# A change to a kernel

A Trainium2 kernel in raw Bass. Each change is traced through the code before it is run; then its result is given, and at the end why.

## The inputs

From the reference program:

~~~python
kernel_name = 'mk_gnn_resnorm_d2_gnn_r32_3a46ba'
~~~

The reference program's inputs, by name, type and shape:

~~~text
x: float32 [50000, 160]
src: int32 [25000]
dst: int32 [25000]
edge_attr_16: float32 [25000, 16]
edge_attr_4: float32 [25000, 4]
edge_attr_64: float32 [25000, 64]
node_vec1: float32 [50000, 1]
L0_gnn_lin1_ws: float32 [64, 64]
L0_gnn_lin1_wv: float32 [32, 32]
L0_gnn_fc_w1: float32 [64, 64]
L0_gnn_fc_w2: float32 [64, 224]
L0_gnn_sc_ws: float32 [64, 96]
L0_gnn_sc_wv: float32 [32, 32]
L0_gnn_lin2_ws: float32 [96, 96]
L0_gnn_lin2_wv: float32 [128, 32]
L1_gnn_Wfc1: float32 [16, 64]
L1_gnn_Wfc2: float32 [64, 192]
L1_gnn_Wsc0: float32 [64, 64]
L1_gnn_Wsc1: float32 [32, 32]
L1_gnn_Wl1_0: float32 [64, 64]
L1_gnn_Wl1_1: float32 [32, 32]
L1_gnn_Wl2_s: float32 [96, 64]
L1_gnn_Wl2_v: float32 [96, 32]
L1_gnn_Wa: float32 [96, 1]
~~~

## The kernel

This version passes the check below. Parts that the changes do not touch are left out, as marked.

~~~python
import math
import numpy as np
import concourse.bass as bass
from concourse import mybir
from contextlib import ExitStack
F32 = mybir.dt.float32
I32 = mybir.dt.int32
ALU = mybir.AluOpType
ACT = mybir.ActivationFunctionType
P = 128
N, E = 50000, 25000
S, V = 64, 32
D = S + 3 * V
M = S + 2 * V
PAIR = 2 * P
NP = -(-E // PAIR)
T = 4
GROUP = T * P
NG = -(-N // GROUP)
N_PAD = NG * GROUP
ROWS = N_PAD + PAIR
H = 64
EPS = 1e-5
WARM = 6
LAYERS = [
    dict(R=64, W=224, SO=96, SG=96, ROW=192, cross=True),
    dict(R=16, W=192, SO=65, SG=64, ROW=162, cross=False),
]
PACK = [("fc1_0", 2 * H), ("fc1_1", 2 * H), ("fc2_0", 224), ("fc2_1", 384),
# ... lines 30 to 36 left out
PACKED = at_
def wait_count(eng, sem, n):
    if not isinstance(n, int) or n > 0:
        eng.wait_ge(sem, n)
def run_stages(eng, base, count, depth, stages, unroll=4):
    assert (count - depth) % unroll == 0
    for k in range(base, base + depth):
        for lag, f in stages:
            if k - lag >= base:
                f(k - lag, k - lag - base, (k - lag) % unroll)
    with eng.Fori(base + depth, base + count - unroll + 1, unroll) as i:
        for r in range(unroll):
            for lag, f in stages:
                f(i + (r - lag), i + (r - lag - base), (base + depth + r - lag) % unroll)
    for k in range(base + count, base + count + depth):
        for lag, f in stages:
            if k - lag < base + count:
                f(k - lag, k - lag - base, (k - lag) % unroll)
def first_of(u, ring):
    return NG + (u - NG) % ring
def landed(j, turn, ring, per=16):
    return (j - turn) * (per // ring) + per
def stored(n, turn, per=16):
    return per * len(range(turn, n, 4))
RING = 8
SHARED = 7
def shared(m):
    return isinstance(m, int) and m >= NG - SHARED
def program(nc, A, out):
    ctx = ExitStack()
    with ctx:
        def sb(name, shape, dt=F32):
            return ctx.enter_context(nc.sbuf_tensor(name, shape, dt))
        def two(name, shape, dt=F32):
            return [sb(f"{name}{u}", shape, dt) for u in range(2)] * (RING // 2)
        def four(name, shape, dt=F32):
            return [sb(f"{name}{u}", shape, dt) for u in range(4)] * (RING // 4)
        def eight(name, shape, dt=F32):
            return [sb(f"{name}{u}", shape, dt) for u in range(RING)]
        def sem(name):
            return ctx.enter_context(nc.semaphore(name))
        def sem4(name):
            return [sem(f"{name}{u}") for u in range(4)] * (RING // 4)
        def dram(name, shape):
            return nc.dram_tensor(name, shape, F32, kind="Internal").ap()
        x1_rows = dram("x1_rows", (N_PAD, D))
        base_rows = dram("base_rows", (N_PAD, D))
        table = [dram(f"table{l}", (ROWS, LAYERS[l]["ROW"])) for l in range(2)]
        ident = sb("ident", [P, P])
        weights = sb("weights", [P, PACKED])
        def packed(name, rows=P):
            return weights[0:rows, PLACE[name]]
        fc1 = [packed("fc1_0"), packed("fc1_1")]
        fc2 = [packed(f"fc2_{l}") for l in range(2)]
# ... lines 91 to 98 left out
        earlier = sb("earlier", [P, PAIR])
# ... lines 100 to 112 left out
        attrT = eight("attrT", [P, P])
# ... lines 114 to 116 left out
        hidT = two("hidT", [P, P])
        hs = two("hs", [P, 2, D + 2 * V])
        mid = two("mid", [P, 2, 352])
# ... lines 120 to 138 left out
        tab2 = [sb(f"tab{h}", [P, 2, T * 192]) for h in range(RING // 2)]
# ... lines 140 to 146 left out
        both = sb("both", [P, 2 * T, 2])
        minus_and_two = sb("minus_and_two", [P, 2, 2 * T])
        norm2 = [sb(f"norm{h}", [P, 2, 2 * T]) for h in range(RING // 2)]
        shift = [norm2[u // 2][:, 0, u % 2 * T:(u % 2 + 1) * T] for u in range(RING)]
        rstd = [norm2[u // 2][:, 1, u % 2 * T:(u % 2 + 1) * T] for u in range(RING)]
        y = four("y", [P, T, D])
        small2 = [sb(f"small{h}", [P, 4, 2, T]) for h in range(RING // 2)]
        W1 = LAYERS[1]["ROW"]
        tab1_2 = [w[:, :, 0:T * W1].rearrange("p g (t c) -> p g t c", c=W1) for w in tab2]
        tab1 = [tab1_2[u // 2][:, u % 2, :, :] for u in range(RING)]
        ps = ctx.enter_context(nc.psum_tensor("ps", [P, 8 * 512], F32))
        def bank(b, n=512):
            return ps[:, b * 512:b * 512 + n]
        xgT_ps = bank(0, 384).rearrange("p (k e) -> p k e", k=3)
        hidT_ps = bank(1)[:, 384:512]
        h_ps = bank(1, 2 * D).rearrange("p (t c) -> p t c", t=2)
        w_ps = [ps[:, 1024:2048].rearrange("p (t c) -> p t c", t=2)[:, :, 0:LAYERS[0]["W"]],
                bank(2, 2 * LAYERS[1]["W"]).rearrange("p (t c) -> p t c", t=2)]
        midT_ps = bank(4, 768).rearrange("p (k e) -> p k e", k=6)
        o_ps = [bank(6, 2 * (L["SO"] + 128)).rearrange("p (t c) -> p t c", t=2) for L in LAYERS]
        sum_ps = [bank(7, 2 * L["ROW"]).rearrange("p (t c) -> p t c", t=2) for L in LAYERS]
        def rows_of(b, n):
            return ps[:, b * 512:(b + 2) * 512].rearrange("p (t c) -> p t c", t=T)[:, :, 0:n]
        n0_ps = [rows_of(2 * u, 192) for u in range(2)]
# ... lines 171 to 178 left out
        s_scaled = sem("weights_scaled")
        s_pconst = sem("pool_constants_made")
        s_step = sem("constants_step")
        s_zero = [sem(f"table{l}_zeroed") for l in range(2)]
        s_src = sem("src_loaded")
        s_attr = [sem(f"attr_loaded{u}") for u in range(RING)]
        s_attr0 = sem("attr_cleared")
        s_drow = sem4("dst_row_loaded")
        s_gather = [sem(f"rows_gathered{u}") for u in range(RING)]
        s_scat = sem4("sums_scattered")
        s_sptick = sem("sp_waited")
        s_atick = sem("act_waited")
        s_dtick = sem("dve_waited")
        s_xz = sem("z_gathered_together")
        s_xgT = sem("xg_turned")
        s_xgTsb = sem("xg_turned_copied")
        s_hid = sem("hidden_done")
        s_hidsb = sem("hidden_copied")
        s_h = sem("h_done")
        s_hs = sem("h_copied")
        s_wd = sem("edge_weights_done")
# ... lines 200 to 202 left out
        s_dot2 = sem("dot_second_sum")
        s_cross = sem("cross_difference")
        s_mid = sem("products_ready")
# ... lines 206 to 264 left out
        for l in range(2):
            SG = LAYERS[l]["SG"]
            v32 = 1 / math.sqrt(32.0)
            scales += [(lin1_m[l][:, 0:S], 1 / 8), (lin1_m[l][:, S:M], v32), (lin1_z[l][:, :], v32),
                       (self_m[l][:, 0:SG], 1 / 8), (self_m[l][:, SG:SG + 2 * V], v32), (self_z[l][:, :], v32)]
        def planes(ap):
            return ap.rearrange("p t (i c) -> p t i c", c=V)
        block = ctx.enter_context(nc.Block())
        @block.sync
        def _(sp):
            sp.dma_start(src_all[:, :], A["src_col"]).then_inc(s_src, 16)
            sp.dma_start(weights[:, :], A["weights"]).then_inc(s_w, 16)
            sp.dma_start(dst_all[:, :], A["dst_col"]).then_inc(s_all, 16)
            sp.dma_start(attr_all[:, :, :].rearrange("p a b -> p (a b)"), A["attr6"]).then_inc(s_all, 16)
            sp.dma_start(a_all[:, :, :].rearrange("p g t -> p (g t)"), A["a_node"]).then_inc(s_all, 16)
            for l in range(2):
                base = l * NP
                def load_attr(j, m, u, early=False):
                    if l == 0 and isinstance(m, int) and 4 <= m < RING and not early:
                        return
                    wait_count(sp, s_hid, j - 7)
                    R2 = 2 * LAYERS[l]["R"]
                    sp.dma_start(attrT[u][0:R2, :], A[f"attrT{l}"][bass.ds(m, 1)].rearrange("a k e -> k (a e)")).then_inc(s_attr[u], 16)
                def load_dst_row(j, m, u):
                    wait_count(sp, s_same, j - 3)
                    sp.dma_start(dst_row[u][:, :], A["dst_row"][bass.ds(m, 1), :].partition_broadcast(P)).then_inc(s_drow[u], 16)
                def clear_table0(j, m, u):
                    if isinstance(m, int) and m == 3:
                        for k in range(4, RING):
                            load_attr(k, k, k, early=True)
                        sp.wait_ge(s_fill, 1)
                        W0 = LAYERS[0]["ROW"]
                        for k in range(25):
                            n = min(2048, ROWS - k * 2048)
                            sp.dma_start(table[0][k * 2048:k * 2048 + n, :].rearrange("(p r) c -> p (r c)", p=P),
                                         zeros[:, 0:n // P * W0]).then_inc(s_zero[0], 16)
                def clear_table1(j, m, u):
                    if not (isinstance(m, int) and m >= NP - 8):
                        sp.wait_ge(s_scat[u % 4], landed(j, u % 4, 4, 32))
                    sp.dma_start(table[1][bass.ds(m * GROUP, GROUP), :].rearrange("(p t) c -> p (t c)", t=T),
                                 zeros[:, 0:T * LAYERS[1]["ROW"]]).then_inc(s_zero[1], 16)
                def load_x1(g, m, u):
                    v = u % 4
                    wait_count(sp, s_bstore[v], landed(g - 4, first_of(v, 4), 4))
                    sp.sem_inc(s_sptick, 1)
                    sp.dma_start(x1g[v][:, :, :].rearrange("p t c -> p (t c)"),
                                 x1_rows[bass.ds(m * GROUP, GROUP), :].rearrange("(p t) c -> p (t c)", t=T)).then_inc(s_x1[v], 32)
                def store_base(g, m, u):
                    v = u % 4
                    sp.wait_ge(s_z1, 2 * (g + 1 - NG))
                    sp.dma_start(base_rows[bass.ds(m * GROUP, GROUP), :].rearrange("(p t) c -> p (t c)", t=T),
                                 x1g[v][:, :, :].rearrange("p t c -> p (t c)")).then_inc(s_bstore[v], 16)
                assert NP == NG
                if l == 1:
                    sp.wait_ge(s_attr0, 1)
                    for u in range(4):
                        sp.wait_ge(s_store[u], stored(NG, u))
                run_stages(sp, base, NP, 10, [(0, load_attr), (0, load_dst_row)] +
                           ([(0, clear_table0), (8, clear_table1)] if l == 0 else [(4, store_base), (0, load_x1)]), RING)
                W = LAYERS[l]["ROW"]
                def load_turned(g, m, u):
                    wait_count(sp, s_xb, g - 7)
                    sp.dma_start(xzT[u][:, :], A["xzT"][bass.ds(m, 1)].rearrange("a k n -> k (a n)")).then_inc(s_nxT[u], 16)
                def load_base(g, m, u):
                    wait_count(sp, s_res, g - 7)
                    sp.sem_inc(s_sptick, 1)
                    sp.dma_start(x1g[u][:, :, :].rearrange("p t c -> p (t c)"),
                                 base_rows[bass.ds(m * GROUP, GROUP), :].rearrange("(p t) c -> p (t c)", t=T)).then_inc(s_base[u], 16)
                def load_table(g, m, u):
                    if isinstance(m, int) and m == 0:
                        for v in range(4):
                            sp.wait_ge(s_scat[v], stored((l + 1) * NP, v, 32))
                    if l == 0:
                        wait_count(sp, s_f, g - 7)
                        sp.sem_inc(s_sptick, 1)
                    wait_count(sp, s_res if l else s_fhalf, g - 7)
                    sp.sem_inc(s_sptick, 1)
                    sp.dma_start(tab2[u // 2][:, u % 2, 0:T * W],
                                 table[l][bass.ds(m * GROUP, GROUP), :].rearrange("(p t) c -> p (t c)", t=T)).then_inc(s_nx[u], 16)
                def store_last():
                    to = x1_rows if l == 0 else out
                    for m in range(NG - SHARED, NG):
                        u = (l * NG + m) % RING
                        sp.wait_ge(s_y, l * NG + m + 1)
                        sp.wait_ge(s_yrest, SHARED * l + m - (NG - SHARED) + 1)
                        sp.dma_start(to[m * GROUP:(m + 1) * GROUP, :].rearrange("(p t) c -> p (t c)", t=T),
                                     y[u][:, :, :].rearrange("p t c -> p (t c)")).then_inc(s_store[u], 16)
# ... lines 352 to 364 left out
        def _(pool):
# ... lines 366 to 376 left out
            for l in range(2):
                rows, width = (A["x_rows"], D + 1) if l == 0 else (x1_rows, D)
                def gather(j):
                    wait_count(pool, s_xgT, j - RING + 1)
                    if l == 0:
                        wait_count(pool, s_ea, j - RING + 1)
                    for t in range(2):
                        at = (j - l * NP) * 2 + t
                        pool.indirect_dma_start(
                            out=xg[j % RING][:, t, 0:width], out_offset=None, in_=rows,
                            in_offset=bass.IndirectOffsetOnAxis(ap=src_all[:, at:at + 1], axis=0)).then_inc(s_gather[j % RING], 16)
                def scatter(j):
# ... lines 389 to 395 left out
                    W = LAYERS[l]["ROW"]
# ... lines 397 to 431 left out
                def factor(g, m, u):
                    if u % 2 == 0:
                        return
                    tt = nc.gpsimd.tensor_tensor
                    h = u // 2
                    q = small2[h]
                    pool.wait_ge(s_q2, g + 1 - NG)
                    tt(q[:, 1, :, :], a_all[:, bass.ds(m - 1, 2), :], q[:, 1, :, :], ALU.mult).then_inc(s_q3, 2)
                    pool.wait_ge(s_q3, g + 1 - NG)
                    tt(q[:, 2, :, :], q[:, 1, :, :], tab1_2[h][:, :, :, 0], ALU.mult).then_inc(s_q4, 2)
                    pool.wait_ge(s_q4, g + 1 - NG)
                    tt(q[:, 3, :, :], q[:, 2, :, :], q[:, 1, :, :], ALU.mult).then_inc(s_q5, 2)
                def tanh_argument(g, m, u):
                    wait_count(pool, s_fhalf, g - 3)
                    pool.sem_inc(s_ptick, 1)
                    pool.wait_ge(s_added, g + 1)
                    pool.sem_inc(s_ptick, 1)
                    half = half_a[:, bass.ds(m, 1), :].rearrange("p g t -> p (g t)").unsqueeze(2).to_broadcast([P, T, V])
                    nc.gpsimd.tensor_tensor(gate[u][:, :, :], tab[u][:, :, S:96], half, ALU.mult).then_inc(s_arg, 1)
                def gated_half(g, m, u):
                    pool.wait_ge(s_scgate, g + 1)
                    pool.sem_inc(s_ptick, 1)
                    wait_count(pool, s_y, g - 7)
                    b = slice(T // 2, T)
                    nc.gpsimd.tensor_tensor(planes(res[u][:, b, S:D]), planes(tab[u][:, b, 96:192]),
                                            gate[u][:, b, :].unsqueeze(2).to_broadcast([P, T // 2, 3, V]), ALU.mult).then_inc(s_fhalf, 1)
# ... lines 458 to 462 left out
        def _(pe):
# ... lines 464 to 466 left out
            for l in range(2):
                L = LAYERS[l]
                SO, R2 = L["SO"], 2 * L["R"]
                def turn_x(j, m, u):
                    pe.wait_ge(s_gather[u], landed(j, u, RING, 32))
                    pe.wait_ge(s_xz, j + 1)
                    wait_count(pe, s_xgTsb, j)
                    for t in range(2):
                        turn(xgT_ps[:, t, :], xg[u][:, t, 0:M], ident[:, :])
                    turn(xgT_ps[0:2 * V, 2, :], xz[u][:, :, :], ident[:, :]).then_inc(s_xgT, 1)
                def hidden(j, m, u):
                    pe.wait_ge(s_attr[u], landed(j, u, RING))
                    wait_count(pe, s_hidsb, j)
                    mm(hidT_ps, fc1[l][:, :], attrT[u][:, :], start=True, stop=True).then_inc(s_hid, 1)
                def first_map(j, m, u):
                    pe.wait_ge(s_xgTsb, j + 1)
                    wait_count(pe, s_hs, j)
                    pe.wait_ge(s_hidsb, j + 1)
                    for t in range(2):
                        mm(h_ps[:, t, 0:M], xgT[u][:, t, :], lin1_m[l][:, :], start=True, stop=True)
                    mm(h_ps[:, :, M:D], xgT[u][:, 2, :], lin1_z[l][:, :], start=True, stop=True).then_inc(s_h, 1)
                def edge_weights(j, m, u):
                    wait_count(pe, s_mid, j)
                    if l == 0:
                        for t in range(2):
                            q = slice(t * H, (t + 1) * H)
                            last = mm(w_ps[0][:, t, :], hidT[u][q, :], fc2[0][q, :], start=True, stop=True)
                    else:
                        last = mm(w_ps[1].rearrange("p t c -> p (t c)"), hidT[u][:, :], fc2[1][:, :], start=True, stop=True)
                    last.then_inc(s_wd, 1)
                def turn_mid(j, m, u):
                    pe.wait_ge(s_mid, j + 1)
                    wait_count(pe, s_midTsb, j)
                    for c in range(2):
                        for t in range(2):
                            last = turn(midT_ps[:, 2 * c + t, :], mid[u][:, t, c * P:(c + 1) * P], ident[:, :])
                    if L["cross"]:
                        for t in range(2):
                            last = turn(midT_ps[0:96, 4 + t, :], mid[u][:, t, 256:352], ident[:, :])
                    last.then_inc(s_midT, 1)
# ... lines 507 to 519 left out
                def sum_pair(j, m, u):
                    pe.wait_ge(s_ms, j + 1)
                    pe.wait_ge(s_mv, j + 1)
                    pe.wait_ge(s_same, j + 1)
                    wait_count(pe, s_sumsb, j)
                    mm(sum_ps[l][:, 0, :], same0[u][:, :], msg[l][u][:, 0, :], start=True, stop=False)
                    mm(sum_ps[l][:, 0, :], same1[u][:, 0:P], msg[l][u][:, 1, :], start=False, stop=True)
                    mm(sum_ps[l][:, 1, :], same1[u][:, P:PAIR], msg[l][u][:, 1, :], start=True, stop=True).then_inc(s_sum, 1)
                def turn1(g, b, u):
                    v = u % 4
                    pe.wait_ge(s_x1[v], landed(g, first_of(v, 4), 4, 32))
                    pe.wait_ge(s_x1z, g + 1 - NG)
                    wait_count(pe, s_nTsb, 2 * (g - NG) + b)
                    for t in range(2):
                        turn(x1T_ps[:, t * P:(t + 1) * P], x1g[v][:, 2 * b + t, 0:M], ident[:, :])
                    turn(z1T_ps, x1z[v][:, 2 * b:2 * b + 2, :], ident[:, :]).then_inc(s_nT, 1)
                def nodes1(g, b, u):
                    v = u % 4
                    pe.wait_ge(s_nTsb, 2 * (g - NG) + b + 1)
                    wait_count(pe, s_z1, 2 * (g - NG) + b)
                    for t in range(2):
                        q = slice((2 * b + t) * P, (2 * b + t + 1) * P)
                        mm(n1_ps[:, t, 0:M], xT[v][:, q], self_m[1][:, :], start=True, stop=True)
                    mm(n1_ps[:, :, M:D], z1T[v][:, b, :], self_z[1][:, 0:2 * V], start=True, stop=True).then_inc(s_n1, 1)
                def turn1a(g, m, u):
                    turn1(g, 0, u)
                def turn1b(g, m, u):
                    turn1(g, 1, u)
                def nodes1a(g, m, u):
                    nodes1(g, 0, u)
                def nodes1b(g, m, u):
                    nodes1(g, 1, u)
# ... lines 552 to 554 left out
                        mm(ps[:, 0:512], ident[:, :], zeros[:, 0:512], start=True, stop=True)
                    pe.wait_ge(s_res, NG)
                if l == 0:
                    run_stages(pe, 0, NP, 10, [(1, first_map), (0, hidden), (1, edge_weights), (0, turn_x),
                                               (3, second_map), (2, turn_mid), (5, sum_pair)], RING)
                else:
                    run_stages(pe, NP, NP, 10, [(1, first_map), (0, hidden), (1, edge_weights), (2, nodes1a), (0, turn_x),
                                                (1, turn1a), (3, second_map), (2, turn_mid), (1, turn1b),
                                                (2, nodes1b), (5, sum_pair)], RING)
                def nodes0(g, m, u):
                    pe.wait_ge(s_nxT[u], landed(g, u, RING))
                    wait_count(pe, s_added, g - 1)
                    o = n0_ps[u]
                    for t in range(T):
                        mm(o[:, t, 0:160], xT[u][:, t * P:(t + 1) * P], self_m[0][:, :], start=True, stop=True)
                    for b in range(2):
                        last = mm(o[:, 2 * b:2 * b + 2, 160:192], zT[u][:, :], self_z[0][:, b * 2 * V:(b + 1) * 2 * V],
                                  start=True, stop=True)
                    last.then_inc(s_np, 1)
                def turn_back(g, m, u):
                    wait_count(pe, s_res, g - 1)
                    for t in range(T):
                        turn(x0_ps[u][:, t, 0:M], xT[u][:, t * P:(t + 1) * P], ident[:, :])
                    for b in range(2):
                        q = slice(b * 2 * V, (b + 1) * 2 * V)
                        last = turn(x0_ps[u][:, 2 * b:2 * b + 2, M:D], zT[u][q, :], ident[q, q])
                    last.then_inc(s_xb, 1)
# ... lines 582 to 587 left out
        def _(act):
            copy = nc.scalar.copy
            for l in range(2):
                L = LAYERS[l]
                SO, W = L["SO"], L["ROW"]
                def copy_h(j, m, u):
                    act.wait_ge(s_h, j + 1)
                    if not (isinstance(j, int) and j == (l + 1) * NP - 1):
                        act.wait_ge(s_hid, j + 2)
                    wait_count(act, s_mid, j - 1)
                    copy(hs[u][:, :, 0:D], h_ps[:, :, :])
                    copy(hs[u][:, :, D:D + 2 * V], h_ps[:, :, S:S + 2 * V]).then_inc(s_hs, 1)
                def hidden_act(j, m, u):
                    act.wait_ge(s_hid, j + 1)
                    wait_count(act, s_wd, j - 1)
                    nc.scalar.activation(hidT[u][:, :], hidT_ps, ACT.Silu).then_inc(s_hidsb, 1)
                def copy_z(j, m, u):
                    act.wait_ge(s_gather[u], landed(j, u, RING, 32))
                    wait_count(act, s_xgT, j - 1)
                    copy(xz[u][:, :, :], xg[u][:, :, M:D]).then_inc(s_xz, 1)
                def copy_xT(j, m, u):
                    act.wait_ge(s_xgT, j + 1)
                    wait_count(act, s_h, j - 1)
                    copy(xgT[u][:, 0:2, :], xgT_ps[:, 0:2, :])
                    copy(xgT[u][0:2 * V, 2, :], xgT_ps[0:2 * V, 2, :]).then_inc(s_xgTsb, 1)
                def copy_message(j, m, u):
                    act.wait_ge(s_o, j + 1)
                    wait_count(act, s_sum, j - 1)
                    copy(msg[l][u][:, :, 0:SO], o_ps[l][:, :, 0:SO]).then_inc(s_ms, 1)
                def copy_midT(j, m, u):
                    act.wait_ge(s_midT, j + 1)
                    wait_count(act, s_o, j - 1)
                    last = copy(midT[u][:, 0:4, :], midT_ps[:, 0:4, :])
                    if L["cross"]:
                        last = copy(midT[u][0:96, 4:6, :], midT_ps[0:96, 4:6, :])
                    last.then_inc(s_midTsb, 1)
                def copy_sums(j, m, u):
                    act.wait_ge(s_sum, j + 1)
                    wait_count(act, s_scat[u % 4], landed(j - 4, u % 4, 4, 32))
                    copy(sums[u][:, :, 0:W], sum_ps[l][:, :, :]).then_inc(s_sumsb, 1)
                def copy_z1(g, m, u):
                    v = u % 4
                    act.wait_ge(s_x1[v], landed(g, first_of(v, 4), 4, 32))
                    wait_count(act, s_nT, 2 * (g - 1 - NG))
                    copy(x1z[v][:, :, :], x1g[v][:, :, M:D]).then_inc(s_x1z, 1)
                def copy_nT(g, b, u):
                    v = u % 4
                    act.wait_ge(s_nT, 2 * (g - NG) + b + 1)
                    wait_count(act, s_n1, 2 * (g - NG - 3) + b)
                    copy(xT[v][:, 2 * b * P:2 * (b + 1) * P], x1T_ps)
                    copy(z1T[v][0:2 * V, b, :], z1T_ps).then_inc(s_nTsb, 1)
                def copy_nTa(g, m, u):
                    copy_nT(g, 0, u)
                def copy_nTb(g, m, u):
                    copy_nT(g, 1, u)
                if l == 0:
                    run_stages(act, 0, NP, 10, [(0, copy_z), (1, copy_h), (0, hidden_act), (0, copy_xT),
                                                (3, copy_message), (2, copy_midT), (5, copy_sums)], RING)
                else:
                    run_stages(act, NP, NP, 10, [(0, copy_z), (1, copy_h), (0, hidden_act), (0, copy_xT),
                                                 (1, copy_nTa), (3, copy_message), (2, copy_midT), (0, copy_z1),
                                                 (1, copy_nTb), (5, copy_sums)], RING)
                def gates(g, m, u):
                    act.wait_ge(s_added, g + 1)
                    wait_count(act, s_y, g - 7)
                    for t in range(T):
                        a = a_all[:, bass.ds(m, 1), t:t + 1].rearrange("p g t -> p (g t)")
                        last = nc.scalar.activation(res[u][:, t, 0:S], tab[u][:, t, 0:S], ACT.Silu, scale=a)
                    last.then_inc(s_silu, 1)
                    act.wait_ge(s_arg, g + 1)
                    nc.scalar.activation(gate[u][:, :, :], gate[u][:, :, :], ACT.Tanh).then_inc(s_gate, 1)
                def normalise(g, m, u):
                    act.wait_ge(s_shift, g + 1)
                    wait_count(act, s_store[u], landed(g - 4, u % 4, 4))
                    for t in range(T // 2 if shared(m) else T):
                        last = nc.scalar.activation(y[u][:, t, :], res[u][:, t, :], ACT.Identity,
                                                    scale=rstd[u][:, t:t + 1], bias=shift[u][:, t:t + 1])
                    last.then_inc(s_y, 1)
                def store(g, m, u):
                    if shared(m):
                        return
                    act.wait_ge(s_y, g + 1)
                    act.sem_inc(s_atick, 1)
                    to = x1_rows if l == 0 else out
                    act.dma_start(to[bass.ds(m * GROUP, GROUP), :].rearrange("(p t) c -> p (t c)", t=T),
                                  y[u][:, :, :].rearrange("p t c -> p (t c)")).then_inc(s_store[u], 16)
                run_stages(act, l * NG, NG, 10 if l else 18, ([(8, normalise), (9, store), (0, gates)] if l == 0 else [(9, store), (8, normalise)]), RING)
        @block.vector
        def _(dve):
# ... lines 677 to 688 left out
            dve.wait_ge(s_pconst, 1)
            nc.vector.tensor_scalar(half_a[:, :, :], a_all[:, :, :], 0.5, None, ALU.mult).then_inc(s_half, 1)
            nc.vector.tensor_copy(dst_f[:, :], dst_all[:, :]).then_inc(s_dstf, 1)
            dve.wait_ge(s_dstf, 1)
            tt(to_spare[:, :], spare_row[:, :, :].rearrange("p j t -> p (j t)"), dst_f[:, :], ALU.subtract).then_inc(s_tsp, 1)
            dve.wait_ge(s_tsp, 1)
            for l in range(2):
                L = LAYERS[l]
                SO = L["SO"]
                def scale_attr(j, m, u):
                    dve.wait_ge(s_gather[u], landed(j, u, RING, 32))
                    at = bass.ds(m * 2, 2)
                    a = xg[u][:, :, D:D + 1].to_broadcast([P, 2, 6])
                    tt(ea_all[:, at, :], attr_all[:, at, :], a, ALU.mult).then_inc(s_ea, 1)
                def products(j, m, u):
                    dve.wait_ge(s_hs, j + 1)
                    if l == 0:
                        dve.wait_ge(s_ea, j + 1)
                    wait_count(dve, s_midT, j - 1)
                    h, w, o = hs[u], w_ps[l], mid[u]
                    hv = h[:, :, S:D + 2 * V].rearrange("p t (i c) -> p t i c", c=V)
                    def comp(k):
                        return ea_all[:, bass.ds(m * 2, 2), k:k + 3].unsqueeze(3).to_broadcast([P, 2, 3, V])
                    def e0(t):
                        return ea_all[:, bass.ds(m * 2 + t, 1), 0:1].rearrange("p a b -> p (a b)")
                    tt(planes(prod[u][:, :, :]), hv[:, :, 0:3, :], comp(1), ALU.mult).then_inc(s_prod, 1)
                    if L["cross"]:
                        tt(planes(crossA[u][:, :, :]), hv[:, :, 1:4, :], comp(3), ALU.mult)
                        tt(planes(crossB[u][:, :, :]), hv[:, :, 2:5, :], comp(2), ALU.mult)
                    dve.wait_ge(s_prod, j + 1)
                    last = tt(dot[u][:, :, :], prod[u][:, :, 0:V], prod[u][:, :, V:2 * V], ALU.add)
                    last.then_inc(s_dot1, 1)
                    dve.wait_ge(s_wd, j + 1)
                    tt(o[:, :, 192:256], h[:, :, 0:S], w[:, :, 64:128], ALU.mult)
                    for t in range(2):
                        stt(o[:, t, 0:S], h[:, t, 0:S], e0(t), w[:, t, 0:S], ALU.mult, ALU.mult)
                    dve.wait_ge(s_dot1, j + 1)
                    tt(dot[u][:, :, :], dot[u][:, :, :], prod[u][:, :, 2 * V:3 * V], ALU.add).then_inc(s_dot2, 1)
                    if L["cross"]:
# ... lines 728 to 733 left out
                    if L["cross"]:
                        dve.wait_ge(s_cross, j + 1)
                        last = tt(planes(o[:, :, 256:352]), planes(crossA[u][:, :, :]),
                                  w[:, :, 192:224].unsqueeze(2).to_broadcast([P, 2, 3, V]), ALU.mult)
                    last.then_inc(s_mid, 1)
                def message_vectors(j, m, u):
                    dve.wait_ge(s_ms, j + 1)
                    wait_count(dve, s_sum, j - 1)
                    e1 = ea_all[:, bass.ds(m * 2, 2), 1:4].unsqueeze(3).to_broadcast([P, 2, 3, V])
                    p32 = o_ps[l][:, :, SO + 3 * V:SO + 4 * V].unsqueeze(2).to_broadcast([P, 2, 3, V])
                    tt(planes(pe1[u][:, :, :]), p32, e1, ALU.mult).then_inc(s_pe1, 1)
                def message_sum(j, m, u):
                    dve.wait_ge(s_pe1, j + 1)
                    tt(msg[l][u][:, :, SO:SO + 3 * V], pe1[u][:, :, :], o_ps[l][:, :, SO:SO + 3 * V], ALU.add).then_inc(s_mv, 1)
                def compare(j, m, u):
                    dve.wait_ge(s_drow[u], landed(j, u % 4, 4))
                    wait_count(dve, s_sum, j - 3)
                    def dst(t):
                        return dst_f[:, bass.ds(m * 2 + t, 1)]
                    nc.vector.tensor_scalar(same0[u][:, :], dst_row[u][:, 0:P], dst(0), None, ALU.is_equal)
                    nc.vector.tensor_scalar(same1[u][:, :], dst_row[u][:, :], dst(1), None, ALU.is_equal).then_inc(s_same, 1)
                def mark_later(j, m, u):
                    dve.wait_ge(s_same, j + 1)
                    dve.sem_inc(s_dtick, 1)
                    ttr = nc.vector.tensor_tensor_reduce
                    ttr(out=junk[:, 0:P], in0=same0[u][:, :], in1=earlier[:, P:PAIR], scale=1.0, scalar=0.0,
                        op0=ALU.mult, op1=ALU.max, accum_out=is_later[u][:, 0:1])
                    ttr(out=junk[:, P:], in0=same1[u][:, :], in1=earlier[:, :], scale=1.0, scalar=0.0,
                        op0=ALU.mult, op1=ALU.max, accum_out=is_later[u][:, 1:2]).then_inc(s_later, 1)
                def step_rows(j, m, u):
                    dve.wait_ge(s_later, j + 1)
                    tt(step[u][:, :], is_later[u][:, :], to_spare[:, bass.ds(m * 2, 2)], ALU.mult).then_inc(s_stepd, 1)
                def choose_rows(j, m, u):
                    dve.wait_ge(s_stepd, j + 1)
                    at = bass.ds(m * 2, 2)
                    tt(row_all[:, at], step[u][:, :], dst_f[:, at], ALU.add).then_inc(s_row, 1)
                def add_self(g, m, b, u):
                    v = u % 4
                    dve.wait_ge(s_n1, 2 * (g - NG) + b + 1)
                    for t in range(2):
                        a = a_all[:, bass.ds(m, 1), 2 * b + t:2 * b + t + 1].rearrange("p g t -> p (g t)")
                        last = stt(x1g[v][:, 2 * b + t, :], n1_ps[:, t, :], a, x1g[v][:, 2 * b + t, :], ALU.mult, ALU.add)
                    last.then_inc(s_z1, 1)
                def add_self_a(g, m, u):
                    add_self(g, m, 0, u)
                def add_self_b(g, m, u):
                    add_self(g, m, 1, u)
                if l == 0:
                    run_stages(dve, 0, NP, 10, [
                        (4, message_vectors), (0, scale_attr), (2, compare), (4, message_sum), (2, mark_later),
                        (1, products), (2, step_rows), (3, choose_rows)], RING)
                else:
                    run_stages(dve, NP, NP, 10, [
                        (4, message_vectors), (2, compare), (4, message_sum), (2, add_self_a), (1, products), (2, add_self_b)], RING)
                if l == 0:
                    dve.wait_ge(s_hid, NP)
                    for u in range(RING):
                        last = nc.vector.memset(attrT[u][:, :], 0.0)
                    last.then_inc(s_attr0, 1)
                def add_table(g, m, u):
                    dve.wait_ge(s_np, g + 1)
                    dve.wait_ge(s_nx[u], landed(g, u, RING))
                    tt(tab[u][:, :, :], n0_ps[u], tab[u][:, :, :], ALU.add).then_inc(s_added, 1)
                def scale_gates(g, m, u):
                    dve.wait_ge(s_gate, g + 1)
                    half = half_a[:, bass.ds(m, 1), :].rearrange("p g t -> p (g t)").unsqueeze(2).to_broadcast([P, T, V])
                    stt(gate[u][:, :, :], gate[u][:, :, :], 1.0, half, ALU.add, ALU.mult).then_inc(s_scgate, 1)
                def gated0(g, m, u):
                    dve.wait_ge(s_scgate, g + 1)
                    wait_count(dve, s_y, g - 7)
                    a = slice(0, T // 2)
                    tt(planes(res[u][:, a, S:D]), planes(tab[u][:, a, 96:192]),
                       gate[u][:, a, :].unsqueeze(2).to_broadcast([P, T // 2, 3, V]), ALU.mult).then_inc(s_f, 1)
                def residual0(g, m, u):
                    dve.wait_ge(s_f, g + 1)
                    dve.sem_inc(s_dtick, 1)
                    dve.wait_ge(s_fhalf, g + 1)
                    dve.sem_inc(s_dtick, 1)
                    dve.wait_ge(s_xb, g + 1)
                    dve.wait_ge(s_silu, g + 1)
                    tt(res[u][:, :, :], res[u][:, :, :], x0_ps[u], ALU.add).then_inc(s_res, 1)
                def normalise_rest(g, m, u):
                    if shared(m):
                        dve.wait_ge(s_shift, g + 1)
                        dve.wait_ge(s_store[u], landed(g - 4, u % 4, 4))
                        for t in range(T // 2, T):
                            last = nc.vector.tensor_scalar(y[u][:, t, :], res[u][:, t, :], rstd[u][:, t:t + 1], shift[u][:, t:t + 1],
                                                           ALU.mult, ALU.add)
                        last.then_inc(s_yrest, 1)
                def mean_factor(g, m, u):
                    if u % 2 == 0:
                        return
                    h = u // 2
                    q = small2[h]
                    for v in (u - 1, u):
                        dve.wait_ge(s_nx[v], landed(g + v - u, v, RING))
                    nc.vector.tensor_scalar(q[:, 0, :, :], tab1_2[h][:, :, :, 161], 1.0, None, ALU.max).then_inc(s_q1, 2)
                    dve.wait_ge(s_q1, g + 1 - NG)
                    nc.vector.reciprocal(q[:, 1, :, :], q[:, 0, :, :]).then_inc(s_q2, 2)
                def table_row1(g, m, u):
                    dve.wait_ge(s_base[u], landed(g, first_of(u, RING), RING))
                    dve.wait_ge(s_q5, g + 1 - NG)
                    wait_count(dve, s_y, g - 7)
                    for t in range(T):
                        last = stt(res[u][:, t, :], tab1[u][:, t, 1:161], small2[u // 2][:, 3, u % 2, t:t + 1], x1g[u][:, t, :],
                                   ALU.mult, ALU.add)
                    last.then_inc(s_res, 1)
                def stats_of(g, m, u):
                    dve.wait_ge(s_res, g + 1)
                    wait_count(dve, s_shift, g - 6 - u % 2)
                    for t in range(T):
                        last = nc.vector.bn_stats(stats[u][:, t, :], res[u][:, t, :])
                    last.then_inc(s_bn, 1)
# ... lines 847 to 850 left out
def weights_of(g):
    w = np.zeros((P, PACKED), np.float32)
    def put(name, row, col, block):
        at = PLACE[name].start + col
        w[row:row + block.shape[0], at:at + block.shape[1]] = block
    for l, (w1, w2, l1s, l1v, scs, scv) in enumerate([
            ("L0_gnn_fc_w1", "L0_gnn_fc_w2", "L0_gnn_lin1_ws", "L0_gnn_lin1_wv", "L0_gnn_sc_ws", "L0_gnn_sc_wv"),
            ("L1_gnn_Wfc1", "L1_gnn_Wfc2", "L1_gnn_Wl1_0", "L1_gnn_Wl1_1", "L1_gnn_Wsc0", "L1_gnn_Wsc1")]):
        R, SG, SO = LAYERS[l]["R"], LAYERS[l]["SG"], LAYERS[l]["SO"]
# ... lines 860 to 880 left out
def kernel(**inputs):
# ... lines 882 to 891 left out
    def edges(v, fill=0):
        p = np.full((NP * PAIR,) + v.shape[1:], fill, v.dtype)
        p[:E] = v
        return p.reshape((NP, 2, P) + v.shape[1:])
# ... lines 896 to 911 left out
    aps = {k[3:]: nc.dram_tensor(k, v.shape, mybir.dt.from_np(v.dtype), kind="ExternalInput").ap()
           for k, v in arrays.items()}
    out = nc.dram_tensor("out_rows", (N_PAD, D), F32, kind="ExternalOutput").ap()
# ... lines 915 to 919 left out
~~~

## The check

Each version is built for the chip and then run in the instruction-level simulator with its race detector on. The run must end, and the outputs must be finite and agree with the reference within bounds. A version can fail by a data race, a semaphore race, a deadlock, NaN or inf, wrong values, a read of memory that it has not written, or a refusal by the build. The simulator fills memory that was never written with NaN and refuses most reads of bytes that still belong to an earlier tile.

## Change 1, to the kernel above

~~~diff
--- before.py
+++ after.py
@@ -81,6 +81,7 @@
             return nc.dram_tensor(name, shape, F32, kind="Internal").ap()
         x1_rows = dram("x1_rows", (N_PAD, D))
         base_rows = dram("base_rows", (N_PAD, D))
+        w1_rows = dram("w1_rows", (NP * P, 2 * 192))
         table = [dram(f"table{l}", (ROWS, LAYERS[l]["ROW"])) for l in range(2)]
         ident = sb("ident", [P, P])
         weights = sb("weights", [P, PACKED])
@@ -151,6 +152,12 @@
         rstd = [norm2[u // 2][:, 1, u % 2 * T:(u % 2 + 1) * T] for u in range(RING)]
         y = four("y", [P, T, D])
         small2 = [sb(f"small{h}", [P, 4, 2, T]) for h in range(RING // 2)]
+        def flat(ap):
+            return ap.rearrange("p a b -> p (a b)")
+        w1_made, w1_read = [[flat(tab2[h + u // 4][:, :, :])[:, u % 4 * 384:(u % 4 + 1) * 384].rearrange("p (t c) -> p t c", t=2)
+                             for u in range(RING)] for h in (0, 2)]
+        attr1T = [flat(y[u // 4][:, :, :])[0:2 * LAYERS[1]["R"], u % 4 * P:(u % 4 + 1) * P] for u in range(RING)]
+        hid1T = [flat(y[2][:, :, :])[:, u % 2 * P:(u % 2 + 1) * P] for u in range(RING)]
         W1 = LAYERS[1]["ROW"]
         tab1_2 = [w[:, :, 0:T * W1].rearrange("p g (t c) -> p g t c", c=W1) for w in tab2]
         tab1 = [tab1_2[u // 2][:, u % 2, :, :] for u in range(RING)]
@@ -159,9 +166,11 @@
             return ps[:, b * 512:b * 512 + n]
         xgT_ps = bank(0, 384).rearrange("p (k e) -> p k e", k=3)
         hidT_ps = bank(1)[:, 384:512]
+        hid1T_ps = bank(0)[:, 384:512]
         h_ps = bank(1, 2 * D).rearrange("p (t c) -> p t c", t=2)
-        w_ps = [ps[:, 1024:2048].rearrange("p (t c) -> p t c", t=2)[:, :, 0:LAYERS[0]["W"]],
-                bank(2, 2 * LAYERS[1]["W"]).rearrange("p (t c) -> p t c", t=2)]
+        w_banks = ps[:, 1024:2048].rearrange("p (t c) -> p t c", t=2)
+        w_ps = w_banks[:, :, 0:LAYERS[0]["W"]]
+        w1_ps = w_banks[:, :, 256:256 + LAYERS[1]["W"]]
         midT_ps = bank(4, 768).rearrange("p (k e) -> p k e", k=6)
         o_ps = [bank(6, 2 * (L["SO"] + 128)).rearrange("p (t c) -> p t c", t=2) for L in LAYERS]
         sum_ps = [bank(7, 2 * L["ROW"]).rearrange("p (t c) -> p t c", t=2) for L in LAYERS]
@@ -182,7 +191,11 @@
         s_zero = [sem(f"table{l}_zeroed") for l in range(2)]
         s_src = sem("src_loaded")
         s_attr = [sem(f"attr_loaded{u}") for u in range(RING)]
-        s_attr0 = sem("attr_cleared")
+        s_hid1 = sem("hidden1_done")
+        s_hid1sb = sem("hidden1_copied")
+        s_w1 = sem("edge_weights1_copied")
+        s_w1store = sem4("edge_weights1_stored")
+        s_w1load = sem4("edge_weights1_loaded")
         s_drow = sem4("dst_row_loaded")
         s_gather = [sem(f"rows_gathered{u}") for u in range(RING)]
         s_scat = sem4("sums_scattered")
@@ -280,11 +293,28 @@
             for l in range(2):
                 base = l * NP
                 def load_attr(j, m, u, early=False):
-                    if l == 0 and isinstance(m, int) and 4 <= m < RING and not early:
+                    if isinstance(m, int) and 4 <= m < RING and not early:
                         return
                     wait_count(sp, s_hid, j - 7)
-                    R2 = 2 * LAYERS[l]["R"]
-                    sp.dma_start(attrT[u][0:R2, :], A[f"attrT{l}"][bass.ds(m, 1)].rearrange("a k e -> k (a e)")).then_inc(s_attr[u], 16)
+                    if not isinstance(m, int):
+                        sp.sem_inc(s_sptick, 1)
+                    wait_count(sp, s_hid1, j - 7)
+                    if not isinstance(m, int):
+                        sp.sem_inc(s_sptick, 1)
+                    sp.dma_start(attrT[u][:, :], A["attrT0"][bass.ds(m, 1)].rearrange("a k e -> k (a e)")).then_inc(s_attr[u], 16)
+                    sp.dma_start(attr1T[u], A["attrT1"][bass.ds(m, 1)].rearrange("a k e -> k (a e)")).then_inc(s_attr[u], 16)
+                def store_weights1(j, m, u):
+                    wait_count(sp, s_w1store[u], landed(j - 4, u % 4, 4))
+                    sp.sem_inc(s_sptick, 1)
+                    sp.wait_ge(s_w1, j + 1)
+                    sp.sem_inc(s_sptick, 1)
+                    sp.dma_start(w1_rows[bass.ds(m * P, P), :], w1_made[u].rearrange("p t c -> p (t c)")).then_inc(s_w1store[u], 16)
+                def load_weights1(j, m, u):
+                    wait_count(sp, s_mid, j - 7)
+                    sp.sem_inc(s_sptick, 1)
+                    wait_count(sp, s_w1load[u], landed(j - 4, first_of(u % 4, 4), 4))
+                    sp.sem_inc(s_sptick, 1)
+                    sp.dma_start(w1_read[u].rearrange("p t c -> p (t c)"), w1_rows[bass.ds(m * P, P), :]).then_inc(s_w1load[u], 16)
                 def load_dst_row(j, m, u):
                     wait_count(sp, s_same, j - 3)
                     sp.dma_start(dst_row[u][:, :], A["dst_row"][bass.ds(m, 1), :].partition_broadcast(P)).then_inc(s_drow[u], 16)
@@ -316,11 +346,15 @@
                                  x1g[v][:, :, :].rearrange("p t c -> p (t c)")).then_inc(s_bstore[v], 16)
                 assert NP == NG
                 if l == 1:
-                    sp.wait_ge(s_attr0, 1)
                     for u in range(4):
                         sp.wait_ge(s_store[u], stored(NG, u))
-                run_stages(sp, base, NP, 10, [(0, load_attr), (0, load_dst_row)] +
-                           ([(0, clear_table0), (8, clear_table1)] if l == 0 else [(4, store_base), (0, load_x1)]), RING)
+                if l == 0:
+                    run_stages(sp, 0, NP, 10, [(0, load_attr), (0, load_dst_row), (0, clear_table0), (5, store_weights1),
+                                               (8, clear_table1)], RING)
+                    for u in range(4):
+                        sp.wait_ge(s_w1store[u], stored(NP, u))
+                else:
+                    run_stages(sp, NP, NP, 10, [(0, load_weights1), (0, load_dst_row), (4, store_base), (0, load_x1)], RING)
                 W = LAYERS[l]["ROW"]
                 def load_turned(g, m, u):
                     wait_count(sp, s_xb, g - 7)
@@ -471,28 +505,34 @@
                     pe.wait_ge(s_gather[u], landed(j, u, RING, 32))
                     pe.wait_ge(s_xz, j + 1)
                     wait_count(pe, s_xgTsb, j)
+                    if l == 0:
+                        pe.wait_ge(s_attr[u], landed(j, u, RING, 32))
+                        wait_count(pe, s_hid1sb, j)
+                        mm(hid1T_ps, fc1[1][0:2 * LAYERS[1]["R"], :], attr1T[u], start=True, stop=True).then_inc(s_hid1, 1)
                     for t in range(2):
                         turn(xgT_ps[:, t, :], xg[u][:, t, 0:M], ident[:, :])
                     turn(xgT_ps[0:2 * V, 2, :], xz[u][:, :, :], ident[:, :]).then_inc(s_xgT, 1)
                 def hidden(j, m, u):
-                    pe.wait_ge(s_attr[u], landed(j, u, RING))
+                    pe.wait_ge(s_attr[u], landed(j, u, RING, 32))
                     wait_count(pe, s_hidsb, j)
-                    mm(hidT_ps, fc1[l][:, :], attrT[u][:, :], start=True, stop=True).then_inc(s_hid, 1)
+                    mm(hidT_ps, fc1[0][:, :], attrT[u][:, :], start=True, stop=True).then_inc(s_hid, 1)
                 def first_map(j, m, u):
                     pe.wait_ge(s_xgTsb, j + 1)
                     wait_count(pe, s_hs, j)
-                    pe.wait_ge(s_hidsb, j + 1)
+                    if l == 0:
+                        pe.wait_ge(s_hidsb, j + 1)
                     for t in range(2):
                         mm(h_ps[:, t, 0:M], xgT[u][:, t, :], lin1_m[l][:, :], start=True, stop=True)
                     mm(h_ps[:, :, M:D], xgT[u][:, 2, :], lin1_z[l][:, :], start=True, stop=True).then_inc(s_h, 1)
                 def edge_weights(j, m, u):
                     wait_count(pe, s_mid, j)
-                    if l == 0:
-                        for t in range(2):
-                            q = slice(t * H, (t + 1) * H)
-                            last = mm(w_ps[0][:, t, :], hidT[u][q, :], fc2[0][q, :], start=True, stop=True)
-                    else:
-                        last = mm(w_ps[1].rearrange("p t c -> p (t c)"), hidT[u][:, :], fc2[1][:, :], start=True, stop=True)
+                    pe.wait_ge(s_hid1sb, j + 1)
+                    wait_count(pe, s_w1, j)
+                    for t in range(2):
+                        mm(w1_ps[:, t, :], hid1T[u], fc2[1][:, t * 192:(t + 1) * 192], start=True, stop=True)
+                    for t in range(2):
+                        q = slice(t * H, (t + 1) * H)
+                        last = mm(w_ps[:, t, :], hidT[u][q, :], fc2[0][q, :], start=True, stop=True)
                     last.then_inc(s_wd, 1)
                 def turn_mid(j, m, u):
                     pe.wait_ge(s_mid, j + 1)
@@ -558,7 +598,7 @@
                     run_stages(pe, 0, NP, 10, [(1, first_map), (0, hidden), (1, edge_weights), (0, turn_x),
                                                (3, second_map), (2, turn_mid), (5, sum_pair)], RING)
                 else:
-                    run_stages(pe, NP, NP, 10, [(1, first_map), (0, hidden), (1, edge_weights), (2, nodes1a), (0, turn_x),
+                    run_stages(pe, NP, NP, 10, [(1, first_map), (2, nodes1a), (0, turn_x),
                                                 (1, turn1a), (3, second_map), (2, turn_mid), (1, turn1b),
                                                 (2, nodes1b), (5, sum_pair)], RING)
                 def nodes0(g, m, u):
@@ -592,7 +632,7 @@
                 SO, W = L["SO"], L["ROW"]
                 def copy_h(j, m, u):
                     act.wait_ge(s_h, j + 1)
-                    if not (isinstance(j, int) and j == (l + 1) * NP - 1):
+                    if l == 0 and not (isinstance(j, int) and j == NP - 1):
                         act.wait_ge(s_hid, j + 2)
                     wait_count(act, s_mid, j - 1)
                     copy(hs[u][:, :, 0:D], h_ps[:, :, :])
@@ -601,6 +641,15 @@
                     act.wait_ge(s_hid, j + 1)
                     wait_count(act, s_wd, j - 1)
                     nc.scalar.activation(hidT[u][:, :], hidT_ps, ACT.Silu).then_inc(s_hidsb, 1)
+                def hidden1_act(j, m, u):
+                    act.wait_ge(s_hid1, j + 1)
+                    act.wait_ge(s_xgT, j + 1)
+                    wait_count(act, s_wd, j - 1)
+                    nc.scalar.activation(hid1T[u], hid1T_ps, ACT.Silu).then_inc(s_hid1sb, 1)
+                def copy_weights1(j, m, u):
+                    act.wait_ge(s_mid, j + 1)
+                    wait_count(act, s_w1store[u], landed(j - RING, u % 4, 4))
+                    copy(w1_made[u], w1_ps).then_inc(s_w1, 1)
                 def copy_z(j, m, u):
                     act.wait_ge(s_gather[u], landed(j, u, RING, 32))
                     wait_count(act, s_xgT, j - 1)
@@ -641,10 +690,10 @@
                 def copy_nTb(g, m, u):
                     copy_nT(g, 1, u)
                 if l == 0:
-                    run_stages(act, 0, NP, 10, [(0, copy_z), (1, copy_h), (0, hidden_act), (0, copy_xT),
-                                                (3, copy_message), (2, copy_midT), (5, copy_sums)], RING)
+                    run_stages(act, 0, NP, 10, [(0, copy_z), (2, copy_weights1), (1, copy_h), (0, hidden_act), (0, copy_xT),
+                                                (0, hidden1_act), (3, copy_message), (2, copy_midT), (5, copy_sums)], RING)
                 else:
-                    run_stages(act, NP, NP, 10, [(0, copy_z), (1, copy_h), (0, hidden_act), (0, copy_xT),
+                    run_stages(act, NP, NP, 10, [(0, copy_z), (1, copy_h), (0, copy_xT),
                                                  (1, copy_nTa), (3, copy_message), (2, copy_midT), (0, copy_z1),
                                                  (1, copy_nTb), (5, copy_sums)], RING)
                 def gates(g, m, u):
@@ -705,7 +754,7 @@
                     if l == 0:
                         dve.wait_ge(s_ea, j + 1)
                     wait_count(dve, s_midT, j - 1)
-                    h, w, o = hs[u], w_ps[l], mid[u]
+                    h, w, o = hs[u], w1_read[u] if l else w_ps, mid[u]
                     hv = h[:, :, S:D + 2 * V].rearrange("p t (i c) -> p t i c", c=V)
                     def comp(k):
                         return ea_all[:, bass.ds(m * 2, 2), k:k + 3].unsqueeze(3).to_broadcast([P, 2, 3, V])
@@ -718,7 +767,10 @@
                     dve.wait_ge(s_prod, j + 1)
                     last = tt(dot[u][:, :, :], prod[u][:, :, 0:V], prod[u][:, :, V:2 * V], ALU.add)
                     last.then_inc(s_dot1, 1)
-                    dve.wait_ge(s_wd, j + 1)
+                    if l == 0:
+                        dve.wait_ge(s_wd, j + 1)
+                    else:
+                        dve.wait_ge(s_w1load[u], landed(j, first_of(u % 4, 4), 4))
                     tt(o[:, :, 192:256], h[:, :, 0:S], w[:, :, 64:128], ALU.mult)
                     for t in range(2):
                         stt(o[:, t, 0:S], h[:, t, 0:S], e0(t), w[:, t, 0:S], ALU.mult, ALU.mult)
@@ -785,11 +837,6 @@
                 else:
                     run_stages(dve, NP, NP, 10, [
                         (4, message_vectors), (2, compare), (4, message_sum), (2, add_self_a), (1, products), (2, add_self_b)], RING)
-                if l == 0:
-                    dve.wait_ge(s_hid, NP)
-                    for u in range(RING):
-                        last = nc.vector.memset(attrT[u][:, :], 0.0)
-                    last.then_inc(s_attr0, 1)
                 def add_table(g, m, u):
                     dve.wait_ge(s_np, g + 1)
                     dve.wait_ge(s_nx[u], landed(g, u, RING))
~~~

### Trace

1. Hunks in order.
 - DRAM `w1_rows` (NP*P, 384) is added.
 - Views `w1_made` (over `tab2[0..1]`), `w1_read` (over `tab2[2..3]`), `attr1T` (over `y[0..1]`) and `hid1T` (over `y[2]`) are added.
 - `hid1T_ps` takes bank 0 columns 384:512. `w_ps` and `w1_ps` share banks 2 and 3.
 - `s_attr0` goes; `s_hid1`, `s_hid1sb`, `s_w1`, `s_w1store` and `s_w1load` come.
 - SP: `load_attr` issues two DMAs per pair in layer 0 only; `store_weights1` and `load_weights1` are new.
 - PE: the second hidden matmul sits in `turn_x`, and both layers' edge weights in `edge_weights`; layer 1 drops `hidden` and `edge_weights`.
 - ACT: `hidden1_act` and `copy_weights1` are new. DVE: `products` reads `w1_read` in layer 1, and the `attrT` memset goes.

2. Shapes. NP = NG = 98. `tab2[h]` holds 2*768 = 1536 floats per partition, and four slots of 384 fill it exactly. `y` holds 4*160 = 640, and `u % 4 * P` ends at 512. `hid1T` ends at 256. `w_ps` columns 0:224 and `w1_ps` columns 256:448 of each bank are disjoint, and each matmul stays in one bank. SBUF does not grow. Net semaphores are +10; the full total cannot be formed from the printed lines.

3. Does dropping the memset leave stale rows in a K=128 matmul? Layer 1 now uses `fc1[1][0:2 * LAYERS[1]["R"], :]` with `attr1T[u]`, both 32 rows, and the old load also filled rows 0:32. Layer 0 has R2 = 128, so the DMA fills every row of `attrT`. The only wait on `s_attr0` left with it.

4. Attribute counts. Two DMAs give 32 per use; `landed(j, u, RING, 32)` is 4*(j-u)+32, so j=0 gives 32, j=8 gives 64, and j=97, u=1 gives 416 = 13*32. Only full sums are waited for. Reload j waits `s_hid` and `s_hid1` at j-7, meaning pair j-8 was read by both matmuls. Pairs 4..7 are loaded once, by the early call at m=3. Closed.

5. Bank 0: can PE write while ACT reads? `turn_x(j)` waits `s_xgTsb` >= j and `s_hid1sb` >= j before its first write, so both reads of pair j-1 are over. `hidden1_act` also waits `s_xgT` >= j+1, so the transposes following the hidden matmul are finished before ACT reads. No pair accumulates across instructions, so the bits cleared by each `start=True` harm nothing.

6. Banks 2 and 3 now have three users. DVE reads `w_ps` after `s_wd` >= j+1. ACT reads `w1_ps` after `act.wait_ge(s_mid, j + 1)`, past those DVE reads. PE writes pair j+1 after `s_mid` >= j+1 and `s_w1` >= j+1. DVE reads pair j+1 only after that PE write. The three take turns.

7. Does the node phase hit bank 3 while ACT copies pair 97? `nodes0` waits only for `s_nxT` and `s_added`. PE first issued `sum_pair(97)`, which waits `s_ms` >= 98. That comes from `copy_message(97)` in ACT trip 100, behind `copy_weights1(97)` in trip 99. The Trainium skill's PSUM page states that the ScalarE queue is strict FIFO, and the increment is attached to the later engine instruction. Ordered.

8. Is there a cycle in layer 0? Take trip k. PE `edge_weights(k-1)` needs `hidden1_act(k-1)` (ACT trip k-1) and `copy_weights1(k-2)` (ACT trip k). The latter follows `copy_z(k)`, which needs gather k and `s_xgT` >= k-1 from PE trip k-2, and it needs products(k-2) in DVE trip k-1. That needs `s_wd` >= k-1 from PE trip k-1 and `copy_h(k-2)` from ACT trip k-1. None reaches forward into PE trip k. ACT `copy_h(k-1)` needs `hidden(k)`, which PE issues before `edge_weights(k-1)`. First trips: `copy_weights1(0)` runs in trip 2 after products(0) of trip 1. Last: PE `edge_weights(97)` in trip 98 and ACT `copy_weights1(97)` in trip 99, within depth 10. No cycle.

9. SP trip k waits for `copy_weights1(k-5)`, ACT trip k-3, whose attributes and destination rows are already issued. At k=5, j=0; the early loads ran at trip 3. `copy_weights1(j)` waits for the store of j-8, issued at SP trip j-3. Closed.

10. Store semaphore. `landed(j - 4, u % 4, 4)` is 0 at j=0..3, 16 at j=4, and 384 = 24*16 at j=97 (u%4=1). Each store waits for its predecessor on that semaphore, so two in flight never share a count, the hazard that the Trainium skill's DMA page describes. ACT's wait on j-8 is 0 at j=4..7 and 16 at j=8: slot 0's old store has landed.

11. Does `hid1T` survive? Slot u%2 is rewritten at pair j after `s_wd` >= j-1, so `edge_weights(j-2)` has read it. Its matmul's increment is on the last of four in-order matmuls.

12. Handover to the layer 0 node phase. SP waits `s_w1store[u]` at `stored(NP, u)` before `load_table` overwrites `tab2`, so every store has left it. `y[0..1]` is written by ACT only after ACT waited `s_hid1` >= 98. `y[2]` is safe because ACT waited `s_mid` >= 98, and DVE waited `s_wd` >= 98 before that. `normalise_rest` on DVE waits for `s_store`, which follows ACT.

13. Layer 1 loads. `w1_rows` is fully written before them. `tab2[2..3]` was read by ACT, Pool and DVE in the node phase. SP waits `s_store[u]` at `stored(NG, u)`, which follows y, shift, `s_res`, `s_fhalf` and `s_silu`: all those reads are over. At j=98, u=2, `first_of(2, 4)` = 98 and the wait value is 0; the reader waits 16; at j=102 the loader waits 16. `s_mid` >= j-7 protects the slot from pair j-8. Row index m = j-98 matches the store's m.

14. Leaving layer 1, `load_table` at m=0 waits `s_scat` for 2*NP pairs, past every products read. In layer 1 `first_map` and `copy_h` drop waits on the hidden layer; bank 1 has no hidden matmul there, and `s_hs` >= j still guards `h_ps`. PE waits `s_res` >= NG before entering. SP trip k `store_base(k-4)` needs DVE trip k-2, whose products use weights of pair k-3, already issued.

15. Operands: `w1_read` starts at partition 0 like `hs`, so the two SBUF inputs share a quadrant. Lines 120 to 138 and 140 to 146, `second_map`, part of `products`, `scatter` and `weights_of` are left out; a hidden alias of `y` or `tab2`, or a stray wait on `s_hid`, cannot be tested.

16. Weighing: no fault found. The riskiest new access is ACT's read of `w1_ps` in banks shared with DVE and PE, closed by `act.wait_ge(s_mid, j + 1)` and `wait_count(pe, s_w1, j)`. The second is the reuse of `tab2[2..3]`, closed by the `s_store` waits. The forecast is a pass, the doubt being in the unseen lines.

Verdict before the run: it passes the check (chance of passing: 84 in 100).

### Result

The version passed the check. It also gave the right result on a Trainium2 chip.

## Why change 1 passed

A near version failed with a data race:

~~~text
PsumBankConflict: PSUM bank conflict (core 0): Activation READ(ps) and the earlier DVE READ(ps) both use PSUM bank 2, partitions 0-31, and nothing orders them: the earlier instruction is DVE instruction #53 and engine Activation is only synchronized with DVE instructions through #36.
Prior Instruction I-9974 : DVE TensorTensor wait:S[dot_second_sum]>=1 out=[dt.float32@mid0_set+64:[[704, 128], [352, 2], [1, 32]]] in=[dt.float32@dot0_set:[[64, 128], [1, 64]], dt.float32@ps_set+1184:[[4096, 128], [512, 2], [1, 32]]] op=AluOpType.mult 
[cut]
~~~

From that version to this one:

~~~diff
--- before.py
+++ after.py
@@ -648,5 +648,5 @@
                     nc.scalar.activation(hid1T[u], hid1T_ps, ACT.Silu).then_inc(s_hid1sb, 1)
                 def copy_weights1(j, m, u):
-                    act.wait_ge(s_wd, j + 1)
+                    act.wait_ge(s_mid, j + 1)
                     wait_count(act, s_w1store[u], landed(j - RING, u % 4, 4))
                     copy(w1_made[u], w1_ps).then_inc(s_w1, 1)
@@ -691,6 +691,6 @@
                     copy_nT(g, 1, u)
                 if l == 0:
-                    run_stages(act, 0, NP, 10, [(0, copy_z), (1, copy_h), (0, hidden_act), (0, copy_xT), (0, hidden1_act),
-                                                (3, copy_message), (2, copy_midT), (1, copy_weights1), (5, copy_sums)], RING)
+                    run_stages(act, 0, NP, 10, [(0, copy_z), (2, copy_weights1), (1, copy_h), (0, hidden_act), (0, copy_xT),
+                                                (0, hidden1_act), (3, copy_message), (2, copy_midT), (5, copy_sums)], RING)
                 else:
                     run_stages(act, NP, NP, 10, [(0, copy_z), (1, copy_h), (0, copy_xT),
~~~

The riskiest spot is banks 2 and 3. There `w_ps` takes columns 0:224 and `w1_ps` columns 256:448 of each bank, so PE writes, DVE reads and ACT reads share banks although their columns differ. The PSUM skill page gives the rule: two engines may not access one bank and quadrant at once, and it includes read against read and disjoint columns.

The order is a chain. DVE reads `w_ps` after `dve.wait_ge(s_wd, j + 1)`. ACT copies `w1_ps` after `act.wait_ge(s_mid, j + 1)`, an increment at the end of `products`. PE writes the next pair after `wait_count(pe, s_mid, j)` and `wait_count(pe, s_w1, j)`.

The near version had `act.wait_ge(s_wd, j + 1)`, which shows only that PE had finished. Its message reports an Activation read and a DVE TensorTensor read, unordered in bank 2, partitions 0-31. The DVE input starts at `ps_set+1184`, element 160 of bank 2, inside `w_ps`, and the output is `mid0_set`, so it belongs to `products`. Its wait `S[dot_second_sum]>=1` places it at pair 0 of layer 0. The Activation instruction is not named in the printed part, but among ACT's layer 0 pair stages only `copy_weights1` reads bank 2.

Moving the copy to lag 2 places it one trip after `products` of the same pair. The wait on `s_mid` gives the order; the effect of the lag alone is not run.

The trace in hindsight. The forecast was right. Step 6 decided it: it lists the three users of banks 2 and 3 and closes the ACT read with `s_mid`, the very line the near version lacked. Step 8 shows that this later wait makes no cycle, and step 7 covers the last pair, 97, before the node phase.

The recounts hold: 416 = 13*32 attribute increments, 384 = 24*16 store increments, and net +10 semaphores.

Step 15 left open a hidden alias of `y` or `tab2`, or a stray `s_hid` wait, in lines left out. The simulator pass shows that none caused a failure there; the separate chip run gave the right result.

To carry over. When a new PSUM tile is placed in a bank and quadrant that another engine already reads, check that its reader and that other engine's accesses are ordered one after the other (here, the reader waits for the last access of that other engine), not only each after the matmul that filled the bank, even if columns are disjoint and both accesses are reads.
